# Deformable sampling, additive attention and a token-selecting feed-forward layer over four images

A Trainium2 kernel in Tile, and a series of changes to it. Each change is traced through the code, then its result is given.

For each of four images the kernel computes convolution offsets and masks, samples the image through banded weights turned into matmuls, and adds an attention result. Tokens then pass through a selection and a feed-forward stage. In `attention` a Python loop runs over 256 blocks, 32 key blocks for each of 8 query chunks, with one lane of operations for each of the scalar, tensor, vector and GpSimd engines. `ready` lets a lane emit an operation only when its `needs` and its buffer ring allow it, and `keep` holds the emitted instructions in that order on their engine. Values are summed in a single `ps_v` buffer, which `gather_values` fills in four parts and `hand_over` reads, while slots and semaphores come from the framework.

## The inputs

The reference program's inputs, by name, type and shape:

~~~text
x: float32 [4, 64, 64, 256]
L0_conv_in_w: float32 [256, 256]
L0_conv_in_b: float32 [256]
L0_conv_out_w: float32 [256, 256]
L0_conv_out_b: float32 [256]
L0_conv_off_w: float32 [256, 144]
L0_conv_off_b: float32 [144]
L0_conv_mask_w: float32 [256, 72]
L0_conv_mask_b: float32 [72]
L0_conv_dw_k: float32 [256, 1, 3, 3]
L0_conv_bn_g: float32 [256]
L0_conv_bn_b: float32 [256]
L0_conv_bn_m: float32 [256]
L0_conv_bn_v: float32 [256]
L1_attn_Wt: float32 [256, 32]
L1_attn_Wx: float32 [32, 256]
L1_attn_bh: float32 [32]
L1_attn_Wa: float32 [32, 1]
L1_attn_ba: float32 [1]
L1_ffn_attention_mask: float32 [8, 1, 1, 4096]
L1_ffn_wr: float32 [256, 1]
L1_ffn_br: float32 [1]
L1_ffn_w1: float32 [256, 1024]
L1_ffn_b1: float32 [1024]
L1_ffn_w2: float32 [1024, 256]
L1_ffn_b2: float32 [256]
~~~

## The kernel

This version passes the check below. Parts that the changes do not touch are left out, as marked.

~~~python
import functools
from contextlib import ExitStack, contextmanager
from types import SimpleNamespace
import concourse.bass as bass
import concourse.tile as tile
from concourse import mybir
from concourse._compat import with_exitstack
from concourse.masks import make_identity
F32 = mybir.dt.float32
R32 = mybir.dt.float32r
I32 = mybir.dt.int32
AF = mybir.ActivationFunctionType
ALU = mybir.AluOpType
AX = mybir.AxisListType
PSUM = bass.MemoryType.PSUM
P = 128
NB, H, W, C = 4, 64, 64, 256
L = H * W
NT = L // P
CC = C // P
G, K2 = 8, 9
GP = G * K2
CG = C // G
GH = G // CC
PITCH = 66
NPOS = (H + 4) * PITCH + 4
SLAB = 8
WIN = 5
QX, QY = 16, 8
WX, WY = QX + WIN - 1, QY + WIN - 1
HALF = WX // 2 * WY
RUN = ((WIN - 1) * WY + WIN) * G
SLOTS = 4
STEPS = 7 * (H // QY) * (W // QX) + 12
LEAD = 2
U = 32
QB = 512
NQ = L // QB
PVB = 8
KC = 128
REACH = 40.0
KH = 2048
FF = 1024
NSEL = L // 2 - 1
NSORT = L // 2
@with_exitstack
def layers_kernel(ctx: ExitStack, tc: tile.TileContext, a, out: bass.AP):
# ... lines 48 to 52 left out
    def scratch(name, shape, dtype=F32):
        return [nc.dram_tensor(f"{name}{n}", shape, dtype, kind="Internal").ap() for n in range(NB)]
# ... lines 55 to 58 left out
    band_d = [nc.dram_tensor(f"band{i}", [P, 2 * HALF * G], F32, kind="Internal").ap() for i in range(SLOTS)]
# ... lines 60 to 66 left out
    const = ctx.enter_context(tc.tile_pool(name="const", bufs=1))
    def load_const(pool, name, shape, src):
        t = pool.tile(shape, F32, name=name)
        nc.sync.dma_start(out=t, in_=src)
        return t
    def load_columns(pool, name, src):
        n = src.shape[0] // P
        return load_const(pool, name, [P, n, 1], src.rearrange("(k p o) -> p k o", p=P, o=1))
    def load_rows(pool, name, src):
        return load_const(pool, name, [P, src.shape[0]], src.partition_broadcast(P))
    ident = const.tile([P, P], F32, name="ident")
    make_identity(nc, ident)
    eps5 = const.tile([P, 1], F32, name="eps5")
    nc.vector.memset(eps5, 1e-5)
    one_c = const.tile([P, 1], F32, name="one_c")
    nc.vector.memset(one_c, 1.0)
    large = const.tile([P, NB], I32, name="large")
    wide = const.tile([1, NB], I32, name="wide")
    omax = const.tile([P, NB, NT], F32, name="omax")
    tmv = const.tile([P, NT, 2], F32, name="tmv")
    wr = load_rows(const, "wr", a["L1_ffn_wr"].rearrange("d o -> (d o)"))
    br = load_rows(const, "br", a["L1_ffn_br"])
    txy = const.tile([P, 2, GP], F32, name="txy")
    gi = const.tile([P, GP], F32, name="gi")
    with tc.tile_pool(name="iot", bufs=1) as iot:
        it = iot.tile([P, 3, GP], I32, name="it")
# ... lines 93 to 97 left out
    def inv_std(pool, var, n, tag):
        r = pool.tile([P, n], F32, tag=tag, name=tag)
        nc.scalar.activation(r, var, AF.Sqrt, bias=eps5)
        nc.vector.reciprocal(r, r)
        return r
    cb = ctx.enter_context(tc.tile_pool(name="cb", bufs=1))
# ... lines 104 to 106 left out
    wqk = cb.tile([P, CC, 4, U], F32, name="wqk")
    bqk = cb.tile([P, 1], F32, name="bqk")
    wa2 = cb.tile([P, 1], F32, name="wa2")
# ... lines 110 to 118 left out
    top = cb.tile([P, 1], F32, name="top")
    nshift = cb.tile([P, 1], F32, name="nshift")
# ... lines 121 to 124 left out
    sel = cb.tile([P, 2, P], F32, name="sel")
    csel = cb.tile([P, 2], F32, name="csel")
    with tc.tile_pool(name="selp", bufs=1) as sp, tc.tile_pool(name="ps_c", bufs=2, space=PSUM) as ps_c:
        wxr = load_const(sp, "wxr", [U, C], a["L1_attn_Wx"])
        for k in range(CC):
            px = ps_c.tile([P, U], F32, tag="pw", name="px")
# ... lines 131 to 134 left out
        ip = sp.tile([P, 2], I32, name="ip")
        fp = sp.tile([P, 2], F32, name="fp")
# ... lines 137 to 140 left out
        grp = sp.tile([P, 4], F32, name="grp")
        bit = sp.tile([P, P], I32, name="bit")
        bitf = sp.tile([P, P], F32, name="bitf")
        acc = sp.tile([P, P], F32, name="acc")
        for blk, (size, first, count) in enumerate(((5, 0, 4), (6, 20, 2))):
# ... lines 146 to 166 left out
            pc = ps_c.tile([P, 1], F32, tag="pw", name="pc")
# ... lines 168 to 174 left out
    below = cb.tile([P, P], F32, name="below")
# ... lines 176 to 179 left out
    ones = cb.tile([P, P], F32, name="ones")
    nc.vector.memset(ones, 1.0)
    tok = cb.tile([P, NT, 2], F32, name="tok")
    slotr = cb.tile([P, P], F32, name="slotr")
    spare = cb.tile([P, 1], F32, name="spare")
    part = cb.tile([P, 1], I32, name="part")
    nibble = cb.tile([P, 15], I32, name="nibble")
    nc.gpsimd.iota(nibble, pattern=[[1, 15]], base=1, channel_multiplier=0)
    with tc.tile_pool(name="iot2", bufs=1) as iot:
        it = iot.tile([P, NT], I32, name="it2")
# ... lines 190 to 192 left out
        it3 = iot.tile([P, P], I32, name="it3")
# ... lines 194 to 197 left out
        nc.vector.tensor_scalar(spare, spare, float(L), None, ALU.add)
    def rows(i):
        return slice(i * P, (i + 1) * P)
    S = SimpleNamespace(gather=True, hold=False, fills=None, left=0, tables=[], listing=True)
    @contextmanager
    def scope(*pools):
        with ExitStack() as st:
            for name, bufs, psum in pools:
                kw = {"space": PSUM} if psum else {}
                setattr(S, name, st.enter_context(tc.tile_pool(name=name, bufs=bufs, **kw)))
            yield
            for name, _, _ in pools:
                delattr(S, name)
# ... lines 211 to 213 left out
        def __init__(self, engine):
            self.engine = engine
        def __getattr__(self, name):
            op = getattr(self.engine, name)
            return lambda *args, **kw: keep(op(*args, **kw))
    pinned = Pinned(nc.vector)
    def offsets_and_weights(images, slab):
# ... lines 221 to 223 left out
        inb2 = ca.tile([P, C], F32, name="inb2")
        inbl = ca.tile([P, C], F32, name="inbl")
        inside = ca.tile([P, PITCH + P + 1], F32, name="inside")
# ... lines 227 to 235 left out
        def by_offset(dst, both, masks):
            for o in range(2):
                nc.vector.tensor_copy(
                    dst[:, o * GP : (o + 1) * GP].rearrange("p (s g) -> p s g", g=G),
                    both.rearrange("p (g s o) -> p o s g", s=K2, o=2)[:, o],
                )
            nc.vector.tensor_copy(
                dst[:, 2 * GP :].rearrange("p (s g) -> p s g", g=G), masks.rearrange("p (g s) -> p s g", s=K2)
            )
        womr = S.a_ld.tile([P, CC, 3 * GP], F32, tag="xt", name="womr")
        nc.sync.dma_start(out=womr[:, :, : 2 * GP], in_=a["L0_conv_off_w"].rearrange("(k p) f -> p k f", p=P))
        nc.sync.dma_start(out=womr[:, :, 2 * GP :], in_=a["L0_conv_mask_w"].rearrange("(k p) f -> p k f", p=P))
        wom = ca.tile([P, CC, 3 * GP], F32, name="wom")
        for k in range(CC):
            by_offset(wom[:, k], womr[:, k, : 2 * GP], womr[:, k, 2 * GP :])
        ombr = S.a_ld.tile([P, 3 * GP], F32, tag="xt", name="ombr")
        nc.sync.dma_start(out=ombr[:, : 2 * GP], in_=a["L0_conv_off_b"].partition_broadcast(P))
        nc.sync.dma_start(out=ombr[:, 2 * GP :], in_=a["L0_conv_mask_b"].partition_broadcast(P))
        omb = ca.tile([P, 1, 3 * GP], F32, name="omb")
# ... lines 255 to 262 left out
        bnsh = ca.tile([P, CC], F32, name="bnsh")
        nc.vector.tensor_mul(bnsh, bns, bnm.rearrange("p k o -> p (k o)"))
        nc.vector.tensor_sub(bnsh, bnb.rearrange("p k o -> p (k o)"), bnsh)
        gavg = ca.tile([P, P // 8, 8], F32, name="gavg")
# ... lines 267 to 272 left out
        w5b = [ca.tile([P, slab, WIN, WY * G], F32, name=f"w5{i}") for i in range(2)]
        for w5 in w5b:
            nc.gpsimd.memset(w5, 0.0)
        diag = ca.tile([P, CC, K2, P], F32, name="diag")
# ... lines 277 to 279 left out
        def front(n):
            xn = S.a_xn.tile([P, CC, PITCH, PITCH], F32, tag="xn", name="xn")
# ... lines 282 to 286 left out
            st = S.a_sm.tile([P, CC, 8, 6], F32, tag="st", name="st")
            mv = S.a_sm.tile([P, CC, 2], F32, tag="mv", name="mv")
            gm = S.a_sm.tile([P, CC], F32, tag="gm", name="gm")
            gv = S.a_sm.tile([P, CC], F32, tag="gv", name="gv")
            gavgf = gavg.rearrange("p a b -> p (a b)")
            xts, ptfs, pgs = {}, {}, []
            def load(s):
                xts[s] = S.a_ld.tile([P, 4, C], F32, tag="xt", name="xt")
                nc.sync.dma_start(
                    out=xts[s], in_=x_d[n, s * 512 : (s + 1) * 512].rearrange("(t p) c -> p t c", p=P)
                )
            def turned(s):
# ... lines 299 to 303 left out
                for k in range(CC):
                    pt = S.a_t.tile([P, 4, P], F32, tag="pt", name="pt")
# ... lines 306 to 315 left out
            def counted(s):
                for k, ptf in enumerate(ptfs.pop(s)):
                    vec.bn_stats(st[:, k, s, :], ptf)
            def of_group(src):
                pgs.append(S.a_t.tile([P, CC], F32, tag="pt", name="pg"))
                pe.matmul(pgs[-1], gavgf, src, start=True, stop=True)
            def means():
                for k in range(CC):
                    vec.bn_aggr(mv[:, k, :], st[:, k].rearrange("p s f -> p (s f)"))
            def variances():
                vec.tensor_copy(gm, pgs[0])
                vec.tensor_sub(gv, mv[:, :, 0], gm)
                vec.tensor_mul(gv, gv, gv)
                vec.tensor_add(gv, gv, mv[:, :, 1])
            def normalised():
                gr = inv_std(S.a_sm, pgs[1], CC, "gr")
                vec.scalar_tensor_tensor(gm, gm, -1.0, gr, ALU.mult, ALU.mult)
                for k in range(CC):
                    inner = xn[:, k, 1 : 1 + H, 1 : 1 + W]
                    nc.scalar.activation(
                        inner, inner, AF.Identity, bias=gm[:, k : k + 1], scale=gr[:, k : k + 1]
                    )
# ... lines 338 to 352 left out
        def image(at):
# ... lines 354 to 356 left out
            def projection(s):
                for i in range(8 * s, 8 * s + 8 + s // 3):
# ... lines 359 to 361 left out
                    pm = S.a_m.tile([P, C], F32, tag="pm", name="pm")
# ... lines 363 to 369 left out
                    xt = S.a_ld.tile([P, C], F32, tag="xt1", name="xt1", bufs=3)
# ... lines 371 to 378 left out
            def pairs(i):
                q0 = LEAD + 2 * PITCH + i * P
                x2 = S.a_ld.tile([P, 2, C], F32, tag="x2", name="x2", bufs=3)
                nc.sync.dma_start(
                    out=x2.rearrange("p c e -> p (c e)"),
                    in_=bass.AP(xt_d[n].tensor, xt_d[n].offset + q0 * C, [[C, P], [1, 2 * C]]),
                )
                tb = S.a_ld.tile([P, G, 2, CG], F32, tag="tb", name="tb", bufs=2)
                nc.scalar.copy(tb.rearrange("p g c e -> p c g e"), x2.rearrange("p c (g e) -> p c g e", g=G))
                nc.scalar.dma_start(out=tabw[q0 : q0 + P], in_=tb.rearrange("p g c e -> p (g c e)"))
            x1s, raws = {}, {}
            def convolution(s):
                x1 = S.a_wk.tile([P, CC, slab * P], F32, tag="x1", name="x1")
                x1s[s] = x1
                r0 = 2 * slab * s
                for k in range(CC):
# ... lines 395 to 406 left out
                    for o in range(0, slab * P, 512):
                        pc = S.a_m.tile([P, 8, W], F32, tag="pm", name="pc")
# ... lines 409 to 418 left out
            def taps(s):
                x1 = x1s.pop(s)
                raw = S.a_wk.tile([P, slab, 3 * GP], F32, tag="raw", name="raw")
                for t in range(0, slab, 2):
                    po = S.a_m.tile([P, 2, 3 * GP], F32, tag="pm", name="po")
# ... lines 424 to 433 left out
                red = S.a_sm.tile([P, slab, G, 1], F32, tag="red", name="red")
# ... lines 435 to 439 left out
            def window(s):
# ... lines 441 to 448 left out
                hat = S.a_w1p.tile([P, 3, slab, 2 * GP], F32, tag="hat", name="hat")
# ... lines 450 to 460 left out
                for ey in range(3):
                    mxy = S.a_w1p.tile([P, 3, slab, GP], F32, tag="mxy", name="mxy")
# ... lines 463 to 515 left out
    def positions(fl, vec):
        pp = S.ps_m.tile([P, 2, NT], F32, tag="pm", name="pp")
        nc.tensor.matmul(pp[:, 0, :], below, fl, start=True, stop=True)
        nc.tensor.matmul(pp[:, 1, :], ones, fl, start=True, stop=True)
        before = [S.two.tile([P, NT], F32, tag=f"bf{i}", name=f"bf{i}") for i in range(2)]
# ... lines 521 to 530 left out
    def list_tokens(n):
        fl = S.two.tile([P, NT], F32, tag="fl", name="fl")
# ... lines 533 to 538 left out
        pl = S.ps_m.tile([P, 2], F32, tag="pm", name="pl")
        for i in range(NT):
            if i % 2 == 0:
                oh = S.sb.tile([P, 2, P], F32, tag="oh", name="oh")
# ... lines 543 to 547 left out
        ls = S.two.tile([P, 2], F32, tag="ls", name="ls")
        nc.vector.tensor_copy(ls, pl)
        uf = S.smp.tile([P, 1], F32, tag="uf", name="uf")
# ... lines 551 to 554 left out
    def exact_rows(n, uf, out_rows):
        ui = S.smp.tile([P, 1], I32, tag="ui", name="ui")
        nc.vector.tensor_copy(ui, uf)
        rf = S.smp.tile([P, 1], F32, tag="rf", name="rf")
        nc.vector.tensor_scalar(rf, uf, float(L - 1), None, ALU.min)
        ri = S.smp.tile([P, 4], I32, tag="rii", name="rii")
# ... lines 561 to 565 left out
        hw = S.smp.tile([P, 2], F32, tag="hw", name="hw")
        nc.vector.tensor_copy(hw, ri[:, 2:4])
        rw = S.dn.tile([P, 3 * GP], F32, tag="rw", name="rw")
# ... lines 569 to 572 left out
        xr = S.sb.tile([P, C], F32, tag="xre", name="xre", bufs=1)
# ... lines 574 to 578 left out
        pos = S.dn.tile([P, 2, GP], F32, tag="pos", name="pos")
# ... lines 580 to 585 left out
        ti = S.dn.tile([P, 2, GP], I32, tag="tii", name="tii")
        fl = S.dn.tile([P, 2, GP], F32, tag="flo", name="flo")
        gt = S.dn.tile([P, 2, GP], F32, tag="gtt", name="gtt")
# ... lines 589 to 598 left out
        wg = S.dn.tile([P, GP, 2, 2], F32, tag="wg", name="wg")
# ... lines 600 to 604 left out
        so = S.dn.tile([P, G, CG], F32, tag="so", name="so")
        for g in range(G):
            ga = S.dn.tile([P, K2, 2, 2, CG], F32, tag="ga", name="ga")
# ... lines 608 to 627 left out
        pt = S.ps_m.tile([P, CC, P], F32, tag="pm", name="pso")
# ... lines 629 to 631 left out
        sT = S.dn.tile([P, CC, P], F32, tag="sT", name="sT")
        nc.vector.tensor_copy(sT, pt)
        yield True
        pm = S.ps_m.tile([P, C], F32, tag="pm", name="pme")
        for k in range(CC):
            nc.tensor.matmul(pm, sT[:, k, :], outw[:, k, :], start=(k == 0), stop=(k == CC - 1))
        tt = S.dn.tile([P, C], F32, tag="tte", name="tte")
        nc.vector.tensor_add(tt, xr, outb)
        nc.vector.tensor_add(tt, pm, tt)
        out_rows.append((ui, tt))
    def put_rows(n, ui, tt):
        nc.gpsimd.indirect_dma_start(
            out=t_d[n], out_offset=bass.IndirectOffsetOnAxis(ap=ui, axis=0), in_=tt, in_offset=None
        )
    def sample_image(n, deep=1):
# ... lines 647 to 652 left out
        def at(i):
            ty, tx = divmod(i, W // QX)
            return slice(QY * ty, QY * (ty + 1)), slice(QX * tx, QX * (tx + 1)), QY * ty, QX * tx
        def weights(i):
            ys, xs, _, _ = at(i)
            slot = band_d[i % SLOTS]
            pitch = 2 * HALF * G
            nc.sync.dma_start(
                out=bass.AP(slot.tensor, slot.offset, [[QX * pitch + G, QY], [pitch + WY * G, QX], [1, RUN]]),
                in_=wc_d[n].rearrange("(y x) c -> y x c", x=W)[ys, xs],
            )
            for b in range(2):
                wq = held[i, "w", b] = S.dn.tile([P, HALF * G], F32, tag="wq", name="wq", bufs=3)
                nc.sync.dma_start(out=wq, in_=slot[:, b * HALF * G : (b + 1) * HALF * G])
        def places(i):
            ys, xs, y0, x0 = at(i)
            for b in range(2):
                xw = held[i, "x", b] = S.dn.tile([P, C], F32, tag="xw", name="xw", bufs=4)
                q0 = LEAD + y0 * PITCH + x0 - 1 + b * WX // 2
                nc.sync.dma_start(
                    out=xw[:HALF],
                    in_=bass.AP(xt_d[n].tensor, xt_d[n].offset + q0 * C, [[C, WX // 2], [PITCH * C, WY], [1, C]]),
                )
            xr = held[i, "r"] = S.dn.tile([P, C], F32, tag="xr", name="xr", bufs=2)
            nc.sync.dma_start(out=xr, in_=x_d[n].rearrange("(y x) c -> y x c", x=W)[ys, xs])
            keep(nc.gpsimd.tensor_add(xr, xr, outb))
        def turned(i, f, b):
            pt = S.ps_m.tile([P, 4, P], F32, tag="pm", name="ptq")
            wq = held[i, "w", b].rearrange("p (q g) -> p g q", g=G)
            for g in range(4):
                keep(nc.tensor.transpose(pt[:HALF, g, :], wq[:, 4 * f + g, :], ident))
            def drain():
                wt = held[i, "t", f, b] = S.dn.tile([P, 4 * P], F32, tag="wt", name="wt", bufs=4)
                keep(nc.vector.tensor_copy(wt[:HALF], pt[:HALF].rearrange("p g q -> p (g q)")))
            return drain
        def summed(i, f):
            pm = S.ps_m.tile([P, P], F32, tag="pm", name="pmq")
            wts = [held.pop((i, "t", f, b)) for b in range(2)]
            for b in range(2):
                for g in range(4):
                    o = CG * (4 * f + g)
                    keep(nc.tensor.matmul(
                        pm[CG * g : CG * (g + 1), :], held[i, "x", b][:HALF, o : o + CG],
                        wts[b][:HALF, rows(g)], start=(b == 0), stop=(b == 1),
                    ))
            def drain():
                if f == 0:
                    held[i, "a"] = S.dn.tile([P, CC, P], F32, tag="ac", name="ac", bufs=2)
                keep(nc.vector.tensor_copy(held[i, "a"][:, f, :], pm))
            return drain
        def sent(i):
            po = S.ps_m.tile([P, C], F32, tag="pm", name="poq")
            ac = held.pop((i, "a"))
            for f in range(CC):
                keep(nc.tensor.matmul(po, ac[:, f, :], outw[:, f, :], start=(f == 0), stop=(f == CC - 1)))
            def drain():
                ys, xs, _, _ = at(i)
                xr = held.pop((i, "r"))
                keep(nc.vector.tensor_add(xr, po, xr))
                nc.sync.dma_start(out=t_d[n][:L].rearrange("(y x) c -> y x c", x=W)[ys, xs], in_=xr)
            return drain
# ... lines 714 to 722 left out
        drains = []
        def fill(op):
            drains.append(op[0](*op[1:]) if op else lambda: None)
        for k, op in enumerate(order):
# ... lines 727 to 751 left out
    def sample_any(n):
# ... lines 753 to 755 left out
        ):
            cur = S.two.tile([P, 1], F32, tag="cur", name="cur")
# ... lines 758 to 764 left out
    def normalise(v, mv):
        r = inv_std(S.two, mv[:, :, 1], NT, "lnr")
        for i in range(NT):
            nc.vector.tensor_scalar(
                v[:, i, :C], v[:, i, :C], mv[:, i, 0:1], r[:, i : i + 1], ALU.subtract, ALU.mult
            )
    def row_stats(mv, row, vec=nc.vector):
        st = S.sb.tile([P, 6], F32, tag="st", name="st2")
        vec.bn_stats(st, row)
        vec.bn_aggr(mv, st)
    def load_tokens(v, src):
        for s in range(8):
            nc.sync.dma_start(
                out=v[:, 4 * s : 4 * s + 4, :C],
                in_=src[s * 512 : (s + 1) * 512].rearrange("(t p) c -> p t c", p=P),
            )
    def transpose4(dst, src, vec=nc.vector):
        pt = S.ps_d.tile([P, CC, 512], F32, tag="d", name="ptt")
        for k in range(CC):
            for t in range(4):
                nc.tensor.transpose(pt[:, k, t * P : (t + 1) * P], src[:, t, k * P : (k + 1) * P], ident)
        vec.tensor_copy(dst, pt)
    def attention_prep(n, v, vec):
# ... lines 788 to 790 left out
        mv = S.two.tile([P, NT, 2], F32, tag="mv", name="mv1")
# ... lines 792 to 796 left out
        nm = S.two.tile([P, NT], F32, tag="lnm", name="lnm")
# ... lines 798 to 801 left out
        least = S.two.tile([P, 8], F32, tag="least", name="least")
        pqs, mms, pks = {}, {}, {}
        def units(s):
            vT = S.rp.tile([P, CC, 512], F32, tag="r", name="vT")
            transpose4(vT, v[:, 4 * s : 4 * s + 4, :], vec)
            pqs[s] = S.ps_n.tile([P, 512], F32, tag="n", name="pq")
            for k in range(CC):
                nc.tensor.matmul(
                    pqs[s], wqk[:, k].rearrange("p j u -> p (j u)"), vT[:, k, :],
                    start=(k == 0), stop=(k == CC - 1),
                )
        def below_zero(s):
            mms[s] = S.sb.tile([P, 512], F32, tag="mm", name="mm", bufs=1)
            vec.tensor_scalar(mms[s], pqs.pop(s), bqk, 0.0, ALU.add, ALU.min)
        def feature(pk, name):
            full = S.rp.tile([P, 2, 512], F32, tag="r", name=f"{name}l")
            high = S.rp.tile([P, 2, 512], F32, tag="r", name=f"{name}h")
            S.tables.append(nc.scalar.activation(full, pk, AF.Exp))
            S.tables.append(nc.scalar.activation(high.bitcast(R32), pk, AF.Exp))
            return full, high
        def put(five, six, t, o):
            for blk, dsts in enumerate((five, six)):
                for dst in dsts:
                    nc.scalar.dma_start(out=dst[:, o], in_=t[:, blk, :])
        def products(s):
            mm = mms.pop(s)
            for which, half in (("k", slice(2 * U, 4 * U)), ("q", slice(0, 2 * U))):
                pk = S.ps_d.tile([P, 2, 512], F32, tag="d", name="pk")
                for blk in range(2):
                    nc.tensor.matmul(pk[:, blk, :], sel[half, blk, :], mm[half], start=True, stop=True)
                pks[s, which] = pk
                fes[s, which] = feature(pk, which)
        k5, k6 = (d[n].rearrange("(h s) g c -> h (s g) c", h=3) for d in (k5_d, k6_d))
        q5, q6, n5, n6 = (d[n].rearrange("(h s) g c -> h (s g) c", h=2) for d in (q5_d, q6_d, n5_d, n6_d))
        def halves(s):
# ... lines 837 to 842 left out
            nl = S.rp.tile([P, 2, 512], F32, tag="r", name="nl")
            nh = S.rp.tile([P, 2, 512], F32, tag="r", name="nh")
# ... lines 845 to 851 left out
        def rests(s):
            o = slice(s * 512, (s + 1) * 512)
            put((k5[1],), (k6[1],), fes.pop((s, "k"))[0], o)
            put((q5[1],), (q6[1],), fes.pop((s, "q"))[0], o)
            put((n5[1],), (n6[1],), fes.pop((s, "n"))[0], o)
# ... lines 857 to 876 left out
        ls = S.two.tile([P, 1], F32, tag="lsm", name="lsm")
        vec.tensor_reduce(ls, least, AX.X, ALU.min)
        pl = S.ps_n.tile([1, P], F32, tag="n", name="plm")
        nc.tensor.matmul(pl, ls, ident, start=True, stop=True)
        lo = S.two.tile([1, 2], F32, tag="lo", name="lo")
# ... lines 882 to 886 left out
    def attention(n, v, beside):
        load = keep(nc.scalar.preload_act_table_set("natural_log_exp_and_others"))
        for ins in S.tables[-24:]:
            tc.add_manual_dep(load.ins, ins.ins.name, in_order, reason="table of functions")
        S.tables.clear()
        qs, ks = {}, {}
        def slot():
            return S.qp.tile([P, 512], F32, tag="q", name="qf")
        def queries(q, which, pair):
            o = slice(q * QB, (q + 1) * QB)
            for g in (2 * pair - 2, 2 * pair - 1):
                t = qs[q, which, g] = slot()
                if pair < 3:
                    for half in range(2):
                        nc.sync.dma_start(
                            out=t[2 * U * half : 2 * U * (half + 1)], in_=(q5_d, n5_d)[which][n][:, g, o]
                        )
                else:
                    nc.sync.dma_start(out=t, in_=(q6_d, n6_d)[which][n][:, g - 4, o])
        def keys(b):
# ... lines 907 to 909 left out
            kf = S.kp.tile([P, 8, KC], F32, tag="kf", name="kf")
# ... lines 911 to 920 left out
        def product(dst, b, which, g):
            moving = qs[b // NT, which, g].bitcast(R32)
            blocks = (g,) if g < 4 else (g, g + 2)
            for i, blk in enumerate(blocks):
                keep(nc.tensor.matmul(
                    dst, ks[b][:, blk, :].bitcast(R32), moving, start=(i == 0), stop=(i == len(blocks) - 1)
                ))
        def below_line(b, pair):
            d = S.ps_d.tile([P, 2, 512], F32, tag="d", name="d")
            for j in range(2):
                product(d[:, j, :], b, 0, 2 * pair - 2 + j)
            if pair == 3 and b % NT == NT - 1 and b + 1 < nb:
                for which, p in ((0, 3), (1, 1), (1, 2)):
                    queries(b // NT + 1, which, p)
            return d
        def above_line(b, pair, j):
            nn = S.ps_n.tile([P, 512], F32, tag="n", name="nn")
            product(nn, b, 1, 2 * pair - 2 + j)
            if pair == 3 and j == 1 and b % NT == NT - 1 and b + 1 < nb:
                queries(b // NT + 1, 1, 3)
            return nn
        def quotient(r, nn, j):
            keep(nc.vector.tensor_tensor(r[:, j, :], nn, r[:, j, :], ALU.mult))
        ets, acc, pend, due, rest, late = {}, {}, [], [], [], [0]
        def weigh(b):
            keep(nc.scalar.activation(ets[b], ets[b], AF.Exp))
            if b % PVB == PVB - 1:
                pend.extend((b - PVB + 1, j, h) for j in range(4) for h in range(4))
        def gather_values():
            if not pend:
                return
            b0, j, h = pend.pop(0)
            q, k0 = divmod(b0, NT)
            if h == 0:
                pv_t = S.ps_v.tile([P, C + 1], F32, tag="pv", name="pv")
                acc["pv"] = pv_t
            pv = acc["pv"]
            hp = PVB // 4
            for i in range(h * hp, (h + 1) * hp):
                keep(nc.tensor.matmul(
                    pv, ets[b0 + i][:, rows(j)], v[:, k0 + i, :], start=(i == 0), stop=(i == PVB - 1)
                ))
            if h == 3:
                due.append((q, k0, j, pv))
        def hand_over():
            if not due:
                if rest:
                    if len(rest) == late[0]:
                        late[0] -= 1
                    rest.pop(0)()
                return
            q, k0, j, pv = due.pop(0)
            if j == 0 and k0 == 0:
                ac_t = S.ap.tile([P, 4, C + 1], F32, tag="acv", name="acv")
                acc["sum"] = ac_t
            ac = acc["sum"]
            if k0 == 0:
                keep(nc.vector.tensor_copy(ac[:, j, :], pv))
            else:
                keep(nc.vector.tensor_add(ac[:, j, :], ac[:, j, :], pv))
            if k0 == NT - PVB:
                i = 4 * q + j
                tr = S.sb.tile([P, C], F32, tag="tr", name="tr", bufs=4)
                nc.sync.dma_start(out=tr, in_=t_d[n][rows(i)])
                t2 = S.sb.tile([P, C], F32, tag="tt", name="t2", bufs=4)
                def divide():
                    es = S.sb.tile([P, 1], F32, tag="es", name="es")
                    keep(nc.vector.reciprocal(es, ac[:, j, C:]))
                    keep(nc.vector.scalar_tensor_tensor(t2, ac[:, j, :C], es, tr, ALU.mult, ALU.add))
                    nc.sync.dma_start(out=t2_d[n][rows(i)], in_=t2)
                rest.insert(len(rest) - late[0], divide)
                rest.append(lambda: row_stats(tmv[:, i, :], t2, pinned))
                late[0] += 1
        nb = NQ * NT
        for which, p in ((0, 2), (0, 1), (0, 3), (1, 1), (1, 2), (1, 3)):
            queries(0, which, p)
# ... lines 997 to 1000 left out
        def emit(op, b):
            nonlocal second
            p = int(op[1]) if op[1:2].isdigit() else 0
            if op[0] == "D":
                ds[b, p] = below_line(b, p)
            elif op[0] == "N":
                ns[b, op] = above_line(b, p, "ab".index(op[2]))
            elif op[0] == "L":
                rs[b, p] = S.rp.tile([P, 2, 512], F32, tag="r", name="r")
                keep(nc.scalar.activation(rs[b, p], ds.pop((b, p)), AF.Ln))
            elif op[0] == "E":
                keep(nc.scalar.activation(rs[b, p], rs[b, p], AF.Exp, scale=-1.0))
            elif op[0] == "m":
                quotient(rs[b, p], ns.pop((b, "N" + op[1:])), "ab".index(op[2]))
            elif op == "s12":
                keep(nc.gpsimd.tensor_tensor(rs[b, 1], rs[b, 1], rs[b, 2], ALU.add))
            elif op == "s3a":
                keep(nc.gpsimd.tensor_tensor(rs[b, 1][:, 0], rs[b, 1][:, 0], rs[b, 3][:, 0], ALU.add))
            elif op == "s3b":
                keep(nc.vector.tensor_add(rs[b, 1][:, 1], rs[b, 1][:, 1], rs[b, 3][:, 1]))
            elif op == "sum":
                et = S.ep.tile([P, 512], F32, tag="et", name="et")
                keep(nc.vector.tensor_add(et, rs[b, 1][:, 0], rs[b, 1][:, 1]))
                ets[b] = et
            elif op == "W":
                weigh(b)
            elif op[0] == "V":
                gather_values()
            elif op == "out":
                hand_over()
            elif op == "side":
                emit("fill", b)
                for side in beside:
                    next(side, None)
            elif op == "fill":
                while S.fills:
                    S.fills.pop(0)()
            elif op == "again":
                second += max(S.left / max(nb - 6 - b, 1) - 1, 0)
                if second >= 1:
                    second = min(second - 1, 1)
                    emit("side", b)
        order = [
            [("L2", 0), ("L1", 0), ("E2", 0), ("E1", 0), ("L3", 0), ("E3", 0), ("W", 2)],
            [("N1a", 1), ("D2", 0), ("N1b", 1), ("Va", 3), ("N2a", 1), ("D1", 0), ("N2b", 1), ("N3a", 1), ("Vb", 3),
             ("D3", 0), ("N3b", 1), ("fill", 0)],
            [("m1a", 1), ("m1b", 1), ("m2a", 1), ("side", 0), ("s3b", 2), ("again", 1), ("m2b", 1), ("sum", 2),
             ("m3a", 1), ("m3b", 1), ("out", 3)],
            [("s12", 1), ("s3a", 1)],
        ]
        needs = {
            "L": ["D{p}"], "E": ["L{p}"], "m": ["E{p}", "N{p}{h}"], "s12": ["m1a", "m1b", "m2a", "m2b"],
            "s3a": ["s12", "m3a"], "s3b": ["s12", "m3b"], "sum": ["s3a", "s3b"], "W": ["sum"], "V": ["W"],
            "out": ["Vb"], "fill": ["side"],
        }
        rings = {
            "D": (2, lambda op, b: [("L" + op[1], b)]),
            "N": (2, lambda op, b: [("m" + op[1:], b)]),
            "L": (6, lambda op, b: [{"1": ("sum", b), "2": ("s12", b), "3": ("s3b", b)}[op[1]]]),
        }
        used = {k: [] for k in rings}
        lanes = [[] for _ in order]
        done = set()
        def ready(op, b):
            p = op[1:2]
            for need in needs.get(op, needs.get(op[0], [])):
                if (need.format(p=p, h=op[2:]), b) not in done:
                    return False
            if op == "Va" and b and ("out", b - 1) not in done:
                return False
            if op[0] in rings and len(used[op[0]]) >= rings[op[0]][0]:
                size, ends = rings[op[0]]
                return all(end in done for end in ends(*used[op[0]][-size]))
            return True
        S.fills = []
        for step in range(nb + 4):
            if step < nb and step % NT == NT // 2 and step // NT + 1 < NQ:
                queries(step // NT + 1, 0, 2)
                queries(step // NT + 1, 0, 1)
            keys(step + 2)
            for lane, ops in zip(lanes, order):
                lane.extend((op, step - lag) for op, lag in ops if 0 <= step - lag < nb)
            while True:
                went = False
                for lane in lanes:
                    while lane and ready(*lane[0]):
                        op, b = lane.pop(0)
                        emit(op, b)
                        done.add((op, b))
                        if op[0] in rings:
                            used[op[0]].append((op, b))
                        went = True
                if not went:
                    break
        assert not any(lanes)
        while pend or due or rest:
            hand_over()
            for _ in range(4):
                gather_values()
        emit("fill", nb)
        S.fills = None
        for side in beside:
            for _ in side:
                pass
    def attention_any(n):
# ... lines 1106 to 1108 left out
        ):
            wt4 = S.one.tile([P, CC, 4, U], F32, name="wt4")
            wx4 = S.one.tile([P, CC, 4, U], F32, name="wx4")
            bh4 = S.one.tile([P, 1], F32, name="bh4")
            wa4 = S.one.tile([P, 1], F32, name="wa4")
# ... lines 1114 to 1119 left out
            wsel = S.one.tile([P, 8, U], F32, name="wsel")
# ... lines 1121 to 1127 left out
            v = S.one.tile([P, NT, C], F32, name="va")
            load_tokens(v, t_d[n])
            mv = S.two.tile([P, NT, 2], F32, tag="mv", name="mva")
# ... lines 1131 to 1133 left out
            kT = S.one.tile([P, L], F32, name="kT")
            for s in range(8):
                vT = S.two.tile([P, CC, 512], F32, tag="vT", name="vTa")
                transpose4(vT, v[:, 4 * s : 4 * s + 4, :])
                pk = S.ps_m.tile([P, 512], F32, tag="pm", name="pka")
# ... lines 1139 to 1144 left out
            al = S.one.tile([P, L], F32, name="al")
            cur = S.one.tile([P, 1], F32, name="cura")
            nc.vector.tensor_copy(cur, part)
            with tc.For_i(0, NT, 1):
                ui = S.two.tile([P, 1], I32, tag="uia", name="uia")
                nc.vector.tensor_copy(ui, cur)
                nc.vector.tensor_scalar(cur, cur, float(P), None, ALU.add)
                tr = S.sb.tile([P, C], F32, tag="tra", name="tra")
# ... lines 1153 to 1155 left out
                m1 = S.two.tile([P, 2], F32, tag="m1", name="m1")
                row_stats(m1, tr)
                r1 = inv_std(S.two, m1[:, 1:2], 1, "r1")
                vq = S.sb.tile([P, C], F32, tag="vq", name="vq")
                nc.vector.tensor_scalar(vq, tr, m1[:, 0:1], r1, ALU.subtract, ALU.mult)
                pt = S.ps_m.tile([P, CC, P], F32, tag="pm", name="pta")
                for k in range(CC):
                    nc.tensor.transpose(pt[:, k, :], vq[:, rows(k)], ident)
                vqT = S.sb.tile([P, CC, P], F32, tag="vqT", name="vqT")
                nc.vector.tensor_copy(vqT, pt)
                pq = S.ps_m.tile([P, P], F32, tag="pm", name="pqa")
# ... lines 1167 to 1171 left out
                qb = S.sb.tile([P, U], F32, tag="qb", name="qb")
# ... lines 1173 to 1176 left out
                mx = S.sb.tile([P, 8], F32, tag="mx", name="mx")
                for h in range(L // KH):
                    pa = [S.ps_a.tile([P, 512], F32, tag=f"pa{c}", name=f"pa{c}") for c in range(4)]
                    for s in range(8):
                        for cg in range(4):
                            q = 8 * cg + s
                            th = S.thp.tile([P, KH], F32, tag="th", name="th")
# ... lines 1184 to 1197 left out
                nm = S.sb.tile([P, 1], F32, tag="nm", name="nm")
                nc.vector.tensor_reduce(nm, mx, AX.X, ALU.max, negate=True)
                es = S.sb.tile([P, 1], F32, tag="es", name="esa")
                nc.scalar.activation(al, al, AF.Exp, bias=nm, accum_out=es)
                nc.vector.reciprocal(es, es)
                pv = S.ps_a.tile([P, C], F32, tag="pa0", name="pva")
                for b in range(8):
                    pt = S.ps_m.tile([P, 4, P], F32, tag="pm", name="pe")
                    for c in range(4):
                        nc.tensor.transpose(pt[:, c, :], al[:, rows(4 * b + c)], ident)
                    eT = S.sb.tile([P, 4, P], F32, tag="eT", name="eT")
# ... lines 1209 to 1214 left out
                t2 = S.sb.tile([P, C], F32, tag="t2a", name="t2a")
# ... lines 1216 to 1222 left out
    def kth_largest(wa, vec):
        junk = S.one.tile([P, 15, NT], F32, name="kjunk")
        def total(part, n):
            pc = S.ps_m.tile([P, n], F32, tag="pm", name="pcn")
            nc.tensor.matmul(pc, ones, part, start=True, stop=True)
            return pc
        part = S.two.tile([P, 15], F32, tag="kp", name="kpart")
        vec.tensor_scalar(junk[:, 0, :], wa, 0.0, None, ALU.is_ge, ALU.add, accum_out=part[:, 0:1])
        sg = S.one.tile([P, 3], F32, name="ksg")
# ... lines 1232 to 1234 left out
        x = S.one.tile([P, 1, NT], F32, name="kx")
        vec.tensor_scalar(x[:, 0, :], wa, sg[:, 2:3], None, ALU.mult)
        th = S.one.tile([P, 1], I32, name="kth")
        vec.memset(th, 0)
        for shift in range(28, -1, -4):
            m = 7 if shift == 28 else 15
            cand = S.two.tile([P, 15, 1], I32, tag="kc", name="kcand")
# ... lines 1242 to 1246 left out
            part = S.two.tile([P, 15], F32, tag="kp", name="kpart")
            vec.tensor_reduce(part[:, :m], junk[:, :m], AX.X, ALU.add)
            fl = S.two.tile([P, 15], F32, tag="kf", name="kflag")
            dg = S.two.tile([P, 1], F32, tag="kd", name="kdigit")
# ... lines 1251 to 1253 left out
            di = S.two.tile([P, 1], I32, tag="ki", name="kdi")
# ... lines 1255 to 1257 left out
        res = S.one.tile([P, 1], F32, name="kres")
        vec.tensor_scalar(res, th.bitcast(F32), sg[:, 2:3], None, ALU.mult)
        return res
    def feed_forward(n, vec):
        v = S.one.tile([P, NT, C + 4], F32, tag="big", name="v2")
# ... lines 1263 to 1267 left out
        tdot = S.one.tile([P, NT], F32, name="tdot")
        for i in range(NT):
            pr = S.sb.tile([P, C], F32, tag="tte", name="pr")
# ... lines 1271 to 1274 left out
        nm = S.one.tile([P, NT], F32, name="nmf")
        vec.scalar_tensor_tensor(nm, tmv[:, :, 0], -1.0, r, ALU.mult, ALU.mult)
        sw = S.one.tile([P, 1], F32, name="sumwr")
        vec.tensor_reduce(sw, wr, AX.X, ALU.add)
        wa = S.one.tile([P, NT], F32, name="wa")
        part2 = S.one.tile([P, NT], F32, name="part2")
# ... lines 1281 to 1283 left out
        r1 = S.one.tile([P, NT], F32, name="r1f")
# ... lines 1285 to 1288 left out
        gt = S.one.tile([P, NT], F32, name="gtf")
        eq = S.one.tile([P, NT], F32, name="eqf")
        cg = S.one.tile([P, 1], F32, name="cgf")
        vec.tensor_scalar(gt, wa, th, None, ALU.is_gt, ALU.add, accum_out=cg)
        vec.tensor_scalar(eq, wa, th, None, ALU.is_equal)
        pg = S.ps_m.tile([P, 1], F32, tag="pm", name="pgt")
        nc.tensor.matmul(pg, ones, cg, start=True, stop=True)
        need = S.one.tile([P, 1], F32, name="need")
# ... lines 1297 to 1301 left out
        other = S.one.tile([P, NT], F32, name="otherf")
# ... lines 1303 to 1306 left out
        ri = S.one.tile([P, NT], I32, name="rif")
# ... lines 1308 to 1318 left out
        for i in range(NT):
            if i % 2 == 0:
                base = S.sb.tile([P, 2, C], F32, tag="base", name="base", bufs=3)
# ... lines 1322 to 1329 left out
        big = S.one.tile([P, NT * (C + 4)], F32, tag="big", name="big")
# ... lines 1331 to 1333 left out
        def chunk(s):
            o = nh + s % 2 * nx
            xs = big[:, o : o + nx].rearrange("p (t c) -> p t c", t=4)
            o = nh + 2 * nx + s % 2 * nv
            vs = big[:, o : o + nv].rearrange("p (t c) -> p t c", t=4)
            get = nc.gpsimd.dma_start(
                out=xs, in_=sort_d[n][s * 512 : (s + 1) * 512].rearrange("(t p) c -> p t c", p=P)
            )
            for ins in put:
                tc.add_manual_dep(get.ins, ins.name, in_order, reason="rows in order")
            si = S.two.tile([P, 4], I32, tag="si", name="si")
            vec.tensor_scalar(si, xs[:, :, C + 3], float(n * L), None, ALU.add)
            for t in range(4):
                nc.scalar.activation(
                    vs[:, t, :], xs[:, t, :C], AF.Identity, bias=xs[:, t, C + 1 : C + 2], scale=xs[:, t, C : C + 1]
                )
            xT = S.row.tile([P, CC, 512], F32, tag="vT", name="xT")
            transpose4(xT, vs, vec)
            nc.gpsimd.tensor_tensor(vs, vs, xs[:, :, :C], ALU.add)
            for t in range(4):
                vec.scalar_tensor_tensor(
                    vs[:, t, :], b2, xs[:, t, C + 2 : C + 3], vs[:, t, :], ALU.mult, ALU.add
                )
            held[s] = xs, vs, si, xT
        chunk(0)
        yield
        for s in range(NSORT // 512):
            xs, vs, si, xT = held.pop(s)
            for f in range(FF // P):
                ph = S.ps_m.tile([P, 512], F32, tag="pm", name="ph")
# ... lines 1364 to 1367 left out
            for t in range(4):
                py = S.ps_m.tile([P, C], F32, tag="pm", name="py")
# ... lines 1370 to 1377 left out
                nc.gpsimd.indirect_dma_start(
                    out=out_rows, out_offset=bass.IndirectOffsetOnAxis(ap=si[:m, t : t + 1], axis=0),
                    in_=vs[:m, t, :], in_offset=None,
                )
                if t == 1 and s + 1 < NSORT // 512:
                    chunk(s + 1)
                yield
    with scope(("one", 1, 0)):
        edge = 2 * (PITCH + 1) * C
        zm = S.one.tile([P, 2 * HALF * G], F32, name="zm")
        nc.gpsimd.memset(zm, 0.0)
        for n in range(NB):
            for d, width in ((xt_d[n].rearrange("q c -> (q c)"), 1), (tab_d[n].rearrange("q c -> (q c)"), 2)):
                for o in (0, (LEAD + (H + 2) * PITCH) * C):
                    nc.scalar.dma_start(
                        out=d[o * width : (o + edge) * width].rearrange("(p c) -> p c", p=P),
                        in_=zm[:, : edge * width // P],
                    )
        for slot in band_d:
            nc.scalar.dma_start(out=slot, in_=zm)
    with scope(
        ("a_one", 1, 0), ("a_xn", 2, 0), ("a_ld", 2, 0), ("a_wk", 2, 0), ("a_w1p", 1, 0), ("a_sm", 2, 0),
        ("smp", 2, 0), ("two", 2, 0), ("sb", 2, 0), ("dn", 1, 0), ("a_t", 2, 1), ("a_m", 3, 1), ("ps_m", 3, 1),
    ):
        slabs = NT * 2 // SLAB
        S.listing = S.gather = False
        first = sample_image(0, 3)
        for at, i in enumerate(offsets_and_weights(range(NB), SLAB // 2)):
            if i == slabs + 1:
                S.listing = S.gather = True
            for _ in range((2, 2, 2, 1, 1)[at % 5] if i < slabs else (2, 2, 2, 2, 1)[at % 5]):
                next(first, None)
        for _ in first:
            pass
    sample_any(0)
    for n in range(NB):
        with scope(("att", 1, 0), ("smp", 2, 0), ("dn", 1, 0)):
            v = S.att.tile([P, NT, C + 1], F32, name="v")
# ... lines 1416 to 1436 left out
            with scope(
                ("two", 2, 0), ("sb", 2, 0), ("ep", 2 * PVB + 1, 0), ("rp", 6, 0), ("ap", 1, 0), ("qp", 16, 0), ("kp", 4, 0),
                ("ps_d", 2, 1), ("ps_n", 2, 1), ("ps_v", 1, 1), ("ps_m", 1, 1),
            ):
                attention(n, v, [sampling])
        attention_any(n)
        if n + 1 < NB:
            sample_any(n + 1)
    with scope(("one", 1, 0), ("two", 2, 0), ("sb", 3, 0), ("row", 2, 0), ("ps_d", 2, 1), ("ps_m", 4, 1)):
        for _ in feed_forward(NB - 1, nc.vector):
            pass
_INS = [
# ... lines 1449 to 1454 left out
_OUTS = [((NB, H, W, C), "float32")]
def kernel(**inputs):
# ... lines 1457 to 1463 left out
    for name in _INS:
        v = _np.ascontiguousarray(inputs[name])
        arrays[f"in_{name}_dram"] = v
        args[name] = nc.dram_tensor(
# ... lines 1468 to 1470 left out
    for i, (shape, dtype) in enumerate(_OUTS):
        dt = _mybir.dt.from_np(_np.dtype(dtype))
        outs.append(nc.dram_tensor(f"out_{i}_dram", shape, dt, kind="ExternalOutput").ap())
# ... lines 1474 to 1478 left out
~~~

## The check

Each version is built for the chip and then run in the instruction-level simulator with its race detector on. The run must end, and the outputs must be finite and agree with the reference within bounds. A version can fail by a data race (a PSUM bank conflict among them), a semaphore race, a deadlock, NaN or inf, wrong values, a read of memory that it has not written, or a refusal by the build. The simulator fills memory that was never written with NaN and refuses most reads of bytes that still belong to an earlier tile. Tile gives a tile its slot at its first write; tiles of one tag take their slots in the order in which the code first writes them, while other ready work may be reordered; a deadlock over slots is found when the kernel is built.

## Change 1, to the kernel above

~~~diff
--- before.py
+++ after.py
@@ -1006,7 +1006,7 @@
             elif op[0] == "N":
                 ns[b, op] = above_line(b, p, "ab".index(op[2]))
             elif op[0] == "L":
-                rs[b, p] = S.rp.tile([P, 2, 512], F32, tag="r", name="r")
+                rs[b, p] = S.rp.tile([P, 2, 512], F32, tag=f"r{p}", name=f"r{p}", bufs=3 if p == 1 else 2)
                 keep(nc.scalar.activation(rs[b, p], ds.pop((b, p)), AF.Ln))
             elif op[0] == "E":
                 keep(nc.scalar.activation(rs[b, p], rs[b, p], AF.Exp, scale=-1.0))
@@ -1020,7 +1020,7 @@
                 keep(nc.vector.tensor_add(rs[b, 1][:, 1], rs[b, 1][:, 1], rs[b, 3][:, 1]))
             elif op == "sum":
                 et = S.ep.tile([P, 512], F32, tag="et", name="et")
-                keep(nc.vector.tensor_add(et, rs[b, 1][:, 0], rs[b, 1][:, 1]))
+                keep(nc.gpsimd.tensor_tensor(et, rs[b, 1][:, 0], rs[b, 1][:, 1], ALU.add))
                 ets[b] = et
             elif op == "W":
                 weigh(b)
@@ -1035,18 +1035,12 @@
             elif op == "fill":
                 while S.fills:
                     S.fills.pop(0)()
-            elif op == "again":
-                second += max(S.left / max(nb - 6 - b, 1) - 1, 0)
-                if second >= 1:
-                    second = min(second - 1, 1)
-                    emit("side", b)
         order = [
-            [("L2", 0), ("L1", 0), ("E2", 0), ("E1", 0), ("L3", 0), ("E3", 0), ("W", 2)],
-            [("N1a", 1), ("D2", 0), ("N1b", 1), ("Va", 3), ("N2a", 1), ("D1", 0), ("N2b", 1), ("N3a", 1), ("Vb", 3),
-             ("D3", 0), ("N3b", 1), ("fill", 0)],
-            [("m1a", 1), ("m1b", 1), ("m2a", 1), ("side", 0), ("s3b", 2), ("again", 1), ("m2b", 1), ("sum", 2),
-             ("m3a", 1), ("m3b", 1), ("out", 3)],
-            [("s12", 1), ("s3a", 1)],
+            [("L1", 1), ("L2", 1), ("E1", 1), ("E2", 1), ("L3", 1), ("W", 3), ("E3", 1)],
+            [("N1a", 1), ("N1b", 1), ("D3", 1), ("Va", 4), ("N2a", 1), ("D1", 0), ("N2b", 1), ("Vb", 4), ("N3a", 1),
+             ("D2", 0), ("N3b", 1), ("fill", 0)],
+            [("m1a", 1), ("m1b", 1), ("m2a", 1), ("m2b", 1), ("m3a", 1), ("m3b", 1), ("out", 4), ("side", 0), ("s3b", 1)],
+            [("s12", 1), ("s3a", 1), ("sum", 1)],
         ]
         needs = {
             "L": ["D{p}"], "E": ["L{p}"], "m": ["E{p}", "N{p}{h}"], "s12": ["m1a", "m1b", "m2a", "m2b"],
@@ -1056,24 +1050,28 @@
         rings = {
             "D": (2, lambda op, b: [("L" + op[1], b)]),
             "N": (2, lambda op, b: [("m" + op[1:], b)]),
-            "L": (6, lambda op, b: [{"1": ("sum", b), "2": ("s12", b), "3": ("s3b", b)}[op[1]]]),
+            "L1": (3, lambda op, b: [("sum", b)]),
+            "L2": (2, lambda op, b: [("s12", b)]),
+            "L3": (2, lambda op, b: [("s3a", b), ("s3b", b)]),
         }
         used = {k: [] for k in rings}
         lanes = [[] for _ in order]
         done = set()
+        def ring(op):
+            return op if op in rings else op[0]
         def ready(op, b):
             p = op[1:2]
-            for need in needs.get(op, needs.get(op[0], [])):
+            for need in needs.get(op) or needs.get(op[0], []):
                 if (need.format(p=p, h=op[2:]), b) not in done:
                     return False
             if op == "Va" and b and ("out", b - 1) not in done:
                 return False
-            if op[0] in rings and len(used[op[0]]) >= rings[op[0]][0]:
-                size, ends = rings[op[0]]
-                return all(end in done for end in ends(*used[op[0]][-size]))
+            if ring(op) in rings and len(used[ring(op)]) >= rings[ring(op)][0]:
+                size, ends = rings[ring(op)]
+                return all(end in done for end in ends(*used[ring(op)][-size]))
             return True
         S.fills = []
-        for step in range(nb + 4):
+        for step in range(nb + 5):
             if step < nb and step % NT == NT // 2 and step // NT + 1 < NQ:
                 queries(step // NT + 1, 0, 2)
                 queries(step // NT + 1, 0, 1)
@@ -1087,8 +1085,8 @@
                         op, b = lane.pop(0)
                         emit(op, b)
                         done.add((op, b))
-                        if op[0] in rings:
-                            used[op[0]].append((op, b))
+                        if ring(op) in rings:
+                            used[ring(op)].append((op, b))
                         went = True
                 if not went:
                     break
@@ -1435,7 +1433,7 @@
                         pass
             S.gather, S.hold = True, False
             with scope(
-                ("two", 2, 0), ("sb", 2, 0), ("ep", 2 * PVB + 1, 0), ("rp", 6, 0), ("ap", 1, 0), ("qp", 16, 0), ("kp", 4, 0),
+                ("two", 2, 0), ("sb", 2, 0), ("ep", 2 * PVB + 1, 0), ("rp", 1, 0), ("ap", 1, 0), ("qp", 16, 0), ("kp", 4, 0),
                 ("ps_d", 2, 1), ("ps_n", 2, 1), ("ps_v", 1, 1), ("ps_m", 1, 1),
             ):
                 attention(n, v, [sampling])
~~~

The change gives `r` separate tags `r1`, `r2` and `r3`, moves `sum` to `nc.gpsimd`, removes `again`, and reorders the lanes with new lags and rings. Two things are to be checked: whether each new `r1`, `r2` or `r3` tile is written only after its slot's last reader is emitted, and whether `hand_over` reads each finished `pv` before `gather_values` writes the next one in `ps_v`'s single slot.

`r1` has three slots, `r2` and `r3` two each. `"L1": (3, lambda op, b: [("sum", b)])` admits a fourth `r1` only after the `sum` that reads the first. `L2` waits on `s12`, and `L3` on `s3a` and `s3b`, the last readers of their tiles. The first place holds.

In step 10 `Va` of block 6 is emitted in the first pass over the lanes, while `pend` is empty. `L3` waits for `D3`, so `W` of block 7 comes in the second pass, and then `Vb` of block 6 pops `h` 0. Step 11 pops 1 and 2. In step 12 `Va` of block 8 pops 3, and `Vb` of block 8 starts a second `pv` before `out` is emitted.

That matmul needs the one `ps_v` slot, held until `out` of block 8 copies the first `pv`. In `keep` order `out` follows `m3a` of block 11 on the vector engine. `m3a` needs `N3a`, which stands behind `Vb` on the tensor engine. The circle closes.

Verdict: it deadlocks.

Result: the version deadlocked.

~~~text
DeadlockException: Deadlock detected!
Tile xr_9844 (needed by I-9845, InstDMACopy from kernel.py::677) is waiting for a slot of tag 'xr' (without tag= or offset=, a tile's tag is its name) of pool 'dn' (bufs=2); all of that tag's slots are held by xr_8886, xr_9367.
Tile ga_10119 (needed by I-10122, InstDMACopy from kernel.py::610) is waiting for a slot of tag 'ga' (without tag= or offset=, a tile's tag is its name) of pool 'dn' (bufs=1); all of that tag's slots are held by ga_9164.
Tile qf_11058 (needed by I-11059, InstDMACopy from kernel.py::905) is waiting for a slot of tag 'q' of pool 'qp' (bufs=16); all of that tag's slots are held by qf_8829, qf_8832, qf_8835, qf_8838, qf_8841, qf_8843, qf_8845, qf_8848, qf_8851, qf_8854, qf_8857, qf_8859, qf_9924, qf_9927, qf_9930, qf_9933.
[cut]
~~~

## Change 2, to the kernel above

~~~diff
--- before.py
+++ after.py
@@ -946,8 +946,8 @@
             keep(nc.scalar.activation(ets[b], ets[b], AF.Exp))
             if b % PVB == PVB - 1:
                 pend.extend((b - PVB + 1, j, h) for j in range(4) for h in range(4))
-        def gather_values():
-            if not pend:
+        def gather_values(b):
+            if not pend or pend[0][0] + PVB > b + 1:
                 return
             b0, j, h = pend.pop(0)
             q, k0 = divmod(b0, NT)
@@ -1006,7 +1006,7 @@
             elif op[0] == "N":
                 ns[b, op] = above_line(b, p, "ab".index(op[2]))
             elif op[0] == "L":
-                rs[b, p] = S.rp.tile([P, 2, 512], F32, tag="r", name="r")
+                rs[b, p] = S.rp.tile([P, 2, 512], F32, tag=f"r{p}", name=f"r{p}", bufs=3 if p == 1 else 2)
                 keep(nc.scalar.activation(rs[b, p], ds.pop((b, p)), AF.Ln))
             elif op[0] == "E":
                 keep(nc.scalar.activation(rs[b, p], rs[b, p], AF.Exp, scale=-1.0))
@@ -1020,12 +1020,12 @@
                 keep(nc.vector.tensor_add(rs[b, 1][:, 1], rs[b, 1][:, 1], rs[b, 3][:, 1]))
             elif op == "sum":
                 et = S.ep.tile([P, 512], F32, tag="et", name="et")
-                keep(nc.vector.tensor_add(et, rs[b, 1][:, 0], rs[b, 1][:, 1]))
+                keep(nc.gpsimd.tensor_tensor(et, rs[b, 1][:, 0], rs[b, 1][:, 1], ALU.add))
                 ets[b] = et
             elif op == "W":
                 weigh(b)
             elif op[0] == "V":
-                gather_values()
+                gather_values(b)
             elif op == "out":
                 hand_over()
             elif op == "side":
@@ -1035,18 +1035,12 @@
             elif op == "fill":
                 while S.fills:
                     S.fills.pop(0)()
-            elif op == "again":
-                second += max(S.left / max(nb - 6 - b, 1) - 1, 0)
-                if second >= 1:
-                    second = min(second - 1, 1)
-                    emit("side", b)
         order = [
-            [("L2", 0), ("L1", 0), ("E2", 0), ("E1", 0), ("L3", 0), ("E3", 0), ("W", 2)],
-            [("N1a", 1), ("D2", 0), ("N1b", 1), ("Va", 3), ("N2a", 1), ("D1", 0), ("N2b", 1), ("N3a", 1), ("Vb", 3),
-             ("D3", 0), ("N3b", 1), ("fill", 0)],
-            [("m1a", 1), ("m1b", 1), ("m2a", 1), ("side", 0), ("s3b", 2), ("again", 1), ("m2b", 1), ("sum", 2),
-             ("m3a", 1), ("m3b", 1), ("out", 3)],
-            [("s12", 1), ("s3a", 1)],
+            [("L1", 1), ("L2", 1), ("E1", 1), ("E2", 1), ("L3", 1), ("W", 3), ("E3", 1)],
+            [("N1a", 1), ("N1b", 1), ("D3", 1), ("Va", 4), ("N2a", 1), ("D1", 0), ("N2b", 1), ("Vb", 4), ("N3a", 1),
+             ("D2", 0), ("N3b", 1), ("fill", 0)],
+            [("m1a", 1), ("m1b", 1), ("m2a", 1), ("m2b", 1), ("m3a", 1), ("m3b", 1), ("out", 4), ("side", 0), ("s3b", 1)],
+            [("s12", 1), ("s3a", 1), ("sum", 1)],
         ]
         needs = {
             "L": ["D{p}"], "E": ["L{p}"], "m": ["E{p}", "N{p}{h}"], "s12": ["m1a", "m1b", "m2a", "m2b"],
@@ -1056,24 +1050,28 @@
         rings = {
             "D": (2, lambda op, b: [("L" + op[1], b)]),
             "N": (2, lambda op, b: [("m" + op[1:], b)]),
-            "L": (6, lambda op, b: [{"1": ("sum", b), "2": ("s12", b), "3": ("s3b", b)}[op[1]]]),
+            "L1": (3, lambda op, b: [("sum", b)]),
+            "L2": (2, lambda op, b: [("s12", b)]),
+            "L3": (2, lambda op, b: [("s3a", b), ("s3b", b)]),
         }
         used = {k: [] for k in rings}
         lanes = [[] for _ in order]
         done = set()
+        def ring(op):
+            return op if op in rings else op[0]
         def ready(op, b):
             p = op[1:2]
-            for need in needs.get(op, needs.get(op[0], [])):
+            for need in needs.get(op) or needs.get(op[0], []):
                 if (need.format(p=p, h=op[2:]), b) not in done:
                     return False
             if op == "Va" and b and ("out", b - 1) not in done:
                 return False
-            if op[0] in rings and len(used[op[0]]) >= rings[op[0]][0]:
-                size, ends = rings[op[0]]
-                return all(end in done for end in ends(*used[op[0]][-size]))
+            if ring(op) in rings and len(used[ring(op)]) >= rings[ring(op)][0]:
+                size, ends = rings[ring(op)]
+                return all(end in done for end in ends(*used[ring(op)][-size]))
             return True
         S.fills = []
-        for step in range(nb + 4):
+        for step in range(nb + 5):
             if step < nb and step % NT == NT // 2 and step // NT + 1 < NQ:
                 queries(step // NT + 1, 0, 2)
                 queries(step // NT + 1, 0, 1)
@@ -1087,8 +1085,8 @@
                         op, b = lane.pop(0)
                         emit(op, b)
                         done.add((op, b))
-                        if op[0] in rings:
-                            used[op[0]].append((op, b))
+                        if ring(op) in rings:
+                            used[ring(op)].append((op, b))
                         went = True
                 if not went:
                     break
@@ -1096,7 +1094,7 @@
         while pend or due or rest:
             hand_over()
             for _ in range(4):
-                gather_values()
+                gather_values(nb)
         emit("fill", nb)
         S.fills = None
         for side in beside:
@@ -1435,7 +1433,7 @@
                         pass
             S.gather, S.hold = True, False
             with scope(
-                ("two", 2, 0), ("sb", 2, 0), ("ep", 2 * PVB + 1, 0), ("rp", 6, 0), ("ap", 1, 0), ("qp", 16, 0), ("kp", 4, 0),
+                ("two", 2, 0), ("sb", 2, 0), ("ep", 2 * PVB + 1, 0), ("rp", 1, 0), ("ap", 1, 0), ("qp", 16, 0), ("kp", 4, 0),
                 ("ps_d", 2, 1), ("ps_n", 2, 1), ("ps_v", 1, 1), ("ps_m", 1, 1),
             ):
                 attention(n, v, [sampling])
~~~

The change splits `r` into three tags, moves `sum` to `nc.gpsimd`, reorders the lanes, and makes `gather_values` take `b` and return early for later blocks. Two things are to be checked: whether every `pv` group starts at a `Va` so that `hand_over` reads it before `ps_v`'s one slot is rewritten, and whether `et` slots are reused only after their last `gather_values` read is emitted.

`W` of block 7 adds 16 entries to `pend` in step 10, between `Va` and `Vb` of block 6. That `Vb` tests `pend[0][0] + PVB > b + 1`, 8 > 7, and returns. `Va` of block 7 tests 8 > 8 and pops `h` 0. Blocks 7 to 14 make 16 calls, so each `Va` pops 0 or 2 and each `Vb` 1 or 3. `out` reads `pv` after `h` 3, and the next `Va` waits for `("out", b - 1)`. In the closing `while` a group can start sooner, but every `m` is emitted by then, so no vector instruction ahead of the read needs a later matmul.

`ep` has 17 slots. The `et` of block `b0` is last read by `Va` of block `b0` + 13, in step `b0` + 17. Its slot goes to block `b0` + 17, whose `sum` is emitted in step `b0` + 18. The group's other seven are last read by step `b0` + 18 and replaced from step `b0` + 19 on. `sum` touches SBUF only, so GpSimd can run it.

Verdict: it passes the check.

Result: the version passed the check.

## Change 3, on top of change 2

~~~diff
--- before.py
+++ after.py
@@ -686,19 +686,19 @@
                 keep(nc.vector.tensor_copy(wt[:HALF], pt[:HALF].rearrange("p g q -> p (g q)")))
             return drain
         def summed(i, f):
-            pm = S.ps_m.tile([P, P], F32, tag="pm", name="pmq")
-            wts = [held.pop((i, "t", f, b)) for b in range(2)]
+            pm = S.ps_m.tile([P, 4, P], F32, tag="pm", name="pmq")
             for b in range(2):
-                for g in range(4):
-                    o = CG * (4 * f + g)
-                    keep(nc.tensor.matmul(
-                        pm[CG * g : CG * (g + 1), :], held[i, "x", b][:HALF, o : o + CG],
-                        wts[b][:HALF, rows(g)], start=(b == 0), stop=(b == 1),
-                    ))
+                xw = held[i, "x", b][:HALF, rows(f)]
+                keep(nc.tensor.matmul(
+                    pm.rearrange("p g q -> p (g q)"), xw, held.pop((i, "t", f, b))[:HALF],
+                    start=(b == 0), stop=(b == 1),
+                ))
             def drain():
                 if f == 0:
                     held[i, "a"] = S.dn.tile([P, CC, P], F32, tag="ac", name="ac", bufs=2)
-                keep(nc.vector.tensor_copy(held[i, "a"][:, f, :], pm))
+                for g in range(4):
+                    o = slice(CG * g, CG * (g + 1))
+                    keep(nc.vector.tensor_copy(held[i, "a"][o, f, :], pm[o, g, :]))
             return drain
         def sent(i):
             po = S.ps_m.tile([P, C], F32, tag="pm", name="poq")
~~~

The change replaces the four per-group matmuls for each `b` in `summed` with one over all 128 channels and 512 columns, and copies four blocks of `pm` into `ac`. Two things are to be checked: whether `pm[o, g, :]` holds exactly group `g`'s channels summed over both halves, and whether the larger `pm` tile fits one bank and its `ps_m` slot wherever `sample_image` runs.

`wt` holds group `4 * f + g` at columns 128g to 128g + 127, and `rows(f)` picks channels 128f to 128f + 127. `HALF` is 120, and both operands are written on all 120 partitions. Each matmul therefore pairs every channel of `f` with every group. Group `g` owns channels from `CG * (4 * f + g)`, which is 128f + 32g, so `pm[o, g, :]` on partitions 32g to 32g + 31 holds exactly its channels. The other blocks are never copied. `start=(b == 0)` overwrites all 512 columns and the second half adds to them. Four copies fill all 128 partitions of `ac` for `f`.

`pm` takes 4 × 128 × 4 = 2,048 bytes per partition, and the Trainium skill's PSUM page gives one bank as 2 KiB and as the limit of one matmul. `ptq` already has shape `[P, 4, P]` under the same tag, so the slot stays one bank: 2 + 3 + 3 banks in the first scope, 4 + 2 + 1 + 1 in attention. Each `summed` still takes one tile, and one `drain` holds all four reads.

Verdict: it passes the check.

Result: the version passed the check.
